# A change to a kernel

A Trainium2 kernel in raw Bass. Each change is traced through the code before it is run; then its result is given, and at the end why.

## The inputs

From the reference program:

~~~python
kernel_name = 'mk_macaron_d1_jaxref_r4_e17090'
_drawn_inputs = setup_inputs
def setup_inputs(seed: int=0):
    np.random.seed(seed)
    _w = jnp.asarray
    def _L0_attn_setup():
        import jax, jax.numpy as jnp
        import numpy as np
        H = 16
        def _alibi_slopes(n):
            start = 2.0 ** (-2.0 ** (-(np.log2(n) - 3)))
            return np.array([start * start ** i for i in range(n)], dtype=np.float32)
        key = jax.random.key(seed)
        ks = jax.random.split(key, 6)
        B, L, C = (2, 512, 256)
        scale = 0.02
        return {'q': jax.random.normal(ks[0], (B, L, C), dtype=jnp.float32), 'Wq': jax.random.normal(ks[1], (C, C), dtype=jnp.float32) * scale, 'Wk': jax.random.normal(ks[2], (C, C), dtype=jnp.float32) * scale, 'Wv': jax.random.normal(ks[3], (C, C), dtype=jnp.float32) * scale, 'Wo': jax.random.normal(ks[4], (C, C), dtype=jnp.float32) * scale, 'bo': jax.random.normal(ks[5], (C,), dtype=jnp.float32) * scale}
    _L0_attn_in = _L0_attn_setup()
    def _L0_ffn_setup():
        import jax, jax.numpy as jnp
        import numpy as np
        DIM = 256
        HIDDEN = 768
        SCALE = 1.0 / 127.0
        def _dequant(w_int, dtype):
            return w_int.astype(dtype) * jnp.asarray(SCALE, dtype)
        key = jax.random.key(seed)
        k_x, k_g, k_u, k_d = jax.random.split(key, 4)
        x = jax.random.normal(k_x, (4, 512, DIM), dtype=jnp.float32)
        w_gate = jax.random.randint(k_g, (HIDDEN, DIM), -127, 128, dtype=jnp.int32)
        w_up = jax.random.randint(k_u, (HIDDEN, DIM), -127, 128, dtype=jnp.int32)
        w_down = jax.random.randint(k_d, (DIM, HIDDEN), -127, 128, dtype=jnp.int32)
        return {'x': x, 'w_gate': w_gate, 'w_up': w_up, 'w_down': w_down}
    _L0_ffn_in = _L0_ffn_setup()
    _d = {'L0_attn_q': _L0_attn_in['q'], 'L0_attn_Wq': _L0_attn_in['Wq'], 'L0_attn_Wk': _L0_attn_in['Wk'], 'L0_attn_Wv': _L0_attn_in['Wv'], 'L0_attn_Wo': _L0_attn_in['Wo'], 'L0_attn_bo': _L0_attn_in['bo'], 'L0_ffn_w_gate': _L0_ffn_in['w_gate'], 'L0_ffn_w_up': _L0_ffn_in['w_up'], 'L0_ffn_w_down': _L0_ffn_in['w_down']}
    _x0 = _d['L0_attn_q']
    _d['L0_attn_q'] = jax.random.normal(jax.random.fold_in(jax.random.key(seed), 1), (8, 512, 256), dtype=_x0.dtype)
    del _x0
    return _d
def setup_inputs(seed=0):
    import zlib
    import numpy as np
    out = dict(_drawn_inputs(seed))
    spreads = {}
    factors = {'L0_attn_Wq': 35.652,
     'L0_attn_Wk': 35.332,
     'L0_attn_Wv': 34.73,
     'L0_attn_Wo': 34.803,
     'L0_attn_bo': 64.0}
    for name, (base, spread) in spreads.items():
        noise = np.random.default_rng([zlib.crc32(name.encode()), seed]).standard_normal(out[name].shape)
        drawn = base * np.exp(spread * noise) if base else spread * noise
        out[name] = jnp.asarray(drawn.astype(out[name].dtype))
    for name, factor in factors.items():
        out[name] = (out[name] * factor).astype(out[name].dtype)
    return out
~~~

## The kernel

This version passes the check below. Parts that the changes do not touch are left out, as marked.

~~~python
from contextlib import ExitStack
import numpy as np
import concourse.bass as bass
from concourse import mybir
F32 = mybir.dt.float32
F32R = mybir.dt.float32r
I32 = mybir.dt.int32
ALU = mybir.AluOpType
ACT = mybir.ActivationFunctionType
P = 128
B, L, C = 8, 512, 256
H, D = 16, 16
FF = 768
TT = L // P
KC = C // P
FT = FF // P
QH = 4
NQ = H // QH
STEPS = 2 * TT
LEAD = 12
SEG = 64
NSEG = L // SEG
ROW_BIAS = 4 * D
ROW_MAX = ROW_BIAS + 4 * NSEG
ROWS = ROW_MAX + 2
DEQ = float(np.float32(1.0 / 127.0))
EXACT = 4096.0
EPS = 1e-5
MAGIC = float(0x5F3759DF)
NEWTON = 3
LINKS = 3 + 3 * NEWTON
LN_OPS = TT + TT + LINKS
def slopes():
    start = 2.0 ** (-2.0 ** (-(np.log2(H) - 3)))
    return np.array([start * start ** i for i in range(H)], dtype=np.float32)
def hi_lo(a):
    a = np.asarray(a, np.float32)
    u = a.view(np.uint32)
    hi = ((u + 0x7FF + ((u >> 12) & 1)) & np.uint32(0xFFFFF000)).view(np.float32)
    return hi, a - hi
# ... lines 41 to 60 left out
    return {"q_bias": qb, "k_bias": kb, "diag_table": diag, "eye_table": np.eye(P, dtype=np.float32)}
FILLS = {
    (0, 3): "heads3_prev", (0, 4): "turn1_prev", (0, 5): "max1", (0, 6): "xt0_next", (0, 7): "xt1_next",
    (1, 0): "qk0_next", (1, 1): "qk1_next", (1, 2): "qk2_next", (1, 3): "heads0", (1, 4): "qk3_next",
    (1, 5): "max2", (1, 6): "v0_next", (1, 7): "out0_prev",
    (2, 0): "v1_next", (2, 1): "out1_prev", (2, 3): "heads1", (2, 5): "max3", (2, 6): "turn0",
    (3, 3): "heads2", (3, 5): "max0_next",
}
ALL_FILLS = list(FILLS.values())
FILLS_BEFORE = ["qk0_next", "qk1_next", "qk2_next", "qk3_next", "v0_next", "v1_next", "max0_next"]
FIRST_FILLS = [f for f in ALL_FILLS if not f.endswith("_prev")]
LAST_FILLS = [f for f in ALL_FILLS if not f.endswith("_next") or f.startswith("xt")]
TAIL_FILLS = ["heads3_prev", "turn1_prev", "out0_prev", "out1_prev"]
def fill_no(b, name):
    if isinstance(b, int):
        if b < 0:
            return FILLS_BEFORE.index(name)
        if b == 0:
            return len(FILLS_BEFORE) + FIRST_FILLS.index(name)
        if b >= B - 1:
            until = len(FILLS_BEFORE) + len(FIRST_FILLS) + (B - 2) * len(ALL_FILLS)
            if b == B - 1:
                return until + LAST_FILLS.index(name)
            return until + len(LAST_FILLS) + TAIL_FILLS.index(name)
    return b * len(ALL_FILLS) + (
        len(FILLS_BEFORE) + len(FIRST_FILLS) - len(ALL_FILLS) + ALL_FILLS.index(name))
HI_KINDS = ("xt", "qk", "turn")
def hi_no(b, name):
    def of(fills):
        return [f for f in fills if f.startswith(HI_KINDS)]
    before, firsts, mids, lasts, tails = map(of, (FILLS_BEFORE, FIRST_FILLS, ALL_FILLS, LAST_FILLS, TAIL_FILLS))
    if isinstance(b, int):
        if b < 0:
            return before.index(name)
        if b == 0:
            return len(before) + firsts.index(name)
        if b >= B - 1:
            until = len(before) + len(firsts) + (B - 2) * len(mids)
            return until + (lasts.index(name) if b == B - 1 else len(lasts) + tails.index(name))
    return b * len(mids) + (len(before) + len(firsts) - len(mids) + mids.index(name))
def build_program(nc, d_x, d_wgu, d_wdn, d_watt, d_bo, d_qb, d_kb, d_diag, d_eye, d_out):
    d_parts = nc.dram_tensor("parts_scratch", (2, P, 2 * 2 * L), F32).ap()
    with ExitStack() as ctx:
        def sem(name):
            return ctx.enter_context(nc.semaphore(name))
        cursor = [-(-nc.sbuf_base // 32) * 32]
        def sb(name, shape, dt=F32, at=None):
            size = 4 * int(np.prod(shape[1:]))
            offset = cursor[0] if at is None else at
            if at is None:
                cursor[0] += -(-size // 32) * 32
            assert offset + size <= nc.sbuf_usable_end
            return nc.alloc_sbuf_tensor_at(name, shape, dt, offset=offset)
        def here():
            return cursor[0]
# ... lines 116 to 120 left out
        wqkv = sb("wqkv", [P, 2, KC, 3 * C], F32R)
# ... lines 122 to 125 left out
        q_aug = sb("q_aug", [P, H, L], F32R)
        wgu_i = sb("wgu_i", [P, KC, 2 * FF], I32, at=here())
        wdn_i = sb("wdn_i", [P, FT, C], I32, at=here() + 4 * KC * 2 * FF)
        k_aug = sb("k_aug", [P, H, L], F32R)
        v_aug = sb("v_aug", [P, TT, H, 2 * D])
        xn = sb("xn", [P, TT, C])
        xnt = sb("xnt", [P, 2, KC, L], F32R)
        row_max = sb("row_max", [P, 2, TT, QH])
# ... lines 134 to 153 left out
        heads = sb("heads", [P, TT, C])
        att_t = sb("att_t", [P, 2, KC, L], F32R)
        max_row = sb("max_row", [2 * QH, L], F32R)
        ps = ctx.enter_context(nc.psum_tensor("ps", [P, 8, L], F32))
        scores_at, max_at, pv, misc = 0, 4, ps[:, 6, :], ps[:, 7, :]
# ... lines 159 to 165 left out
        ln_step, xn_ready = sem("ln_step"), sem("xn_ready")
# ... lines 167 to 169 left out
        filled, drained, hi_ready = sem("filled"), sem("drained"), sem("hi_ready")
        s1_done, s1_used = sem("s1_done"), sem("s1_used")
        neg_hi, neg_ready = sem("neg_hi"), sem("neg_ready")
        aug_done = [sem(f"aug_done{n}") for n in range(NQ)]
        parts_out = sem("parts_out")
        max_moved = sem("max_moved")
        st_done, exp_done, fixed = sem("st_done"), sem("exp_done"), sem("fixed")
        pv_done, heads_t_ready, den_ready, v_ready = (sem(n) for n in ("pv_done", "heads_t_ready", "den_ready", "v_ready"))
        block = ctx.enter_context(nc.Block())
        def wait(eng, s, value):
            if not (isinstance(value, int) and value <= 0):
                eng.wait_ge(s, value)
        def turns(eng, body):
            body(0)
            with eng.Fori(1, B - 1) as b:
                body(b)
            body(B - 1)
        def first(b):
            return isinstance(b, int) and b == 0
        def last(b):
            return isinstance(b, int) and b == B - 1
        def fills_of(b):
            return FIRST_FILLS if first(b) else LAST_FILLS if last(b) else ALL_FILLS
        def x_of(b, tile, n=1):
            at = b * (TT * C) + tile * C
            return x_sb[:, bass.ds(at, n * C)]
        def fill_parts(b, name):
            base = name.split("_")[0]
            seq = b + 1 if name.endswith("_next") else b - 1 if name.endswith("_prev") else b
            return seq, base[:-1], int(base[-1])
        @block.sync
        def _(sp):
# ... lines 202 to 211 left out
            def put_parts(half):
                sp.dma_start(d_parts[half], parts[:, half, :, :, :].rearrange("p a b t -> p (a b t)").bitcast(F32)
                             ).then_inc(parts_out, 16)
            def get_rows(quad, count):
                sp.wait_ge(parts_out, 16 * count)
                half = quad // 2
                these = slice(QH * (quad % 2), QH * (quad % 2 + 1))
                for rep in range(2):
                    for part in range(2):
                        for is_k, aug, r in ((0, q_aug, (2 * rep + part) * D), (1, k_aug, (2 * part + rep) * D)):
                            src = d_parts[half].rearrange("(h d) (a b t) -> d h a b t", d=D, a=2, b=2)
                            sp.dma_start(aug[r:r + D, quad * QH:(quad + 1) * QH, :].bitcast(F32),
                                         src[:, these, is_k, part, :]).then_inc(aug_done[quad], 16)
            def move_max(quad, made):
                sp.wait_ge(drained, made + 1)
                for part in range(2):
                    sp.dma_start(q_aug[ROW_MAX + part:ROW_MAX + part + 1, quad * QH:(quad + 1) * QH, :].bitcast(F32),
                                 max_row[part * QH:(part + 1) * QH, :].bitcast(F32)).then_inc(max_moved, 16)
            for half in range(2):
                sp.wait_ge(drained, fill_no(-1, f"qk{2 * half + 1}_next") + 1)
                put_parts(half)
                for quad in (2 * half, 2 * half + 1):
                    get_rows(quad, half + 1)
            move_max(0, fill_no(-1, "max0_next"))
            def turn(b):
                for n in range(NQ):
                    if n + 1 < NQ:
                        move_max(n + 1, fill_no(b, f"max{n + 1}"))
                    elif not last(b):
                        move_max(0, fill_no(b, "max0_next"))
                    if not last(b):
                        steps = STEPS + 4 if n == 0 else (n + 1) * STEPS
                        sp.wait_ge(st_done, b * (NQ * STEPS) + steps)
                        if n < 2:
                            put_parts(n)
                        get_rows(n, 2 * b + (3 if n == 0 else 4))
            turns(sp, turn)
            def store(b):
                sp.wait_ge(ffn[1]["y_used"], 2 * b + 2)
                sp.dma_start(d_out[b], x_of(b, 0, TT)).then_inc(stored, 16)
            for b in range(B):
                store(b)
            sp.wait_ge(stored, 16 * B)
        @block.gpsimd
        def _(pool):
            pool.wait_ge(w_seen, 3)
            nc.gpsimd.partition_all_reduce(w_top[:, :], w_max[:, 2:3], P, bass.bass_isa.ReduceOp.max).then_inc(w_reduced, 1)
            pool.wait_ge(w_ready, 2)
            pool.wait_ge(watt_ready, 1)
            pool.dma_start(q_aug[ROW_BIAS:ROW_MAX, :, :], d_qb).then_inc(aug_in, 16)
            pool.dma_start(k_aug[ROW_BIAS:ROWS, :, :],
                           d_kb.rearrange("r (o t) -> r o t", o=1).to_broadcast([ROWS - ROW_BIAS, H, L])
# ... lines 264 to 266 left out
            def split_hidden(w, b):
                s = ffn[w]
                for f in range(FT):
                    pool.wait_ge(s["hid_hi"], FT * b + f + 1)
                    nc.gpsimd.tensor_tensor(hid_r[:, 1, f, :], hid[:, f % 2, :], hid_r[:, 0, f, :].bitcast(F32),
                                            ALU.subtract).then_inc(s["hid_lo"], 1)
            turns(pool, lambda b: split_hidden(0, b))
            def place_v(b, quad):
                nc.gpsimd.tensor_copy(
                    v_aug[:, :, quad * QH:(quad + 1) * QH, 0:D],
                    v_new[:, :, quad * QH * D:(quad + 1) * QH * D].rearrange("p t (g d) -> p t g d", g=QH),
                ).then_inc(v_ready, 1)
            pool.wait_ge(drained, fill_no(-1, "v1_next") + 1)
            for quad in range(3):
                place_v(0, quad)
            pool.wait_ge(att_in, 16 * 2)
            def add_bo(b):
                pool.wait_ge(xn_ready, TT * (B + b) + TT)
                for tile in range(TT):
                    nc.gpsimd.tensor_tensor(x_of(b, tile), x_of(b, tile), bo[:], ALU.add).then_inc(bo_added, 1)
            add_bo(0)
            def turn(b):
                for n in range(NQ):
                    for s in range(STEPS):
                        kt, pair = s // 2, s % 2
                        g = b * (NQ * STEPS) + n * STEPS + s
                        if (n, s) == (0, 3) and not first(b):
                            pool.wait_ge(pv_done, b * (NQ * TT))
                        if (n, s) == (2, 4) and not last(b):
                            pool.wait_ge(pv_done, b * (NQ * TT) + 2 * TT)
                            pool.wait_ge(drained, fill_no(b, "v1_next") + 1)
                        if (n, s) == (3, 4) and not last(b):
                            pool.wait_ge(pv_done, b * (NQ * TT) + 3 * TT)
                        pool.wait_ge(exp_done, g + 1)
                        tile = probs[:, kt % 2, 2 * pair:2 * pair + 2, kt * P:(kt + 1) * P]
                        nc.gpsimd.tensor_tensor(tile, tile, diag[:, n * QH + 2 * pair:n * QH + 2 * pair + 2, :],
                                                ALU.mult).then_inc(fixed, 1)
                        if (n, s) == (0, 3):
                            place_v(b, 3)
                        if not last(b):
                            if (n, s) == (1, 0):
                                add_bo(b + 1)
                            if (n, s) == (2, 4):
                                place_v(b + 1, 0)
                                place_v(b + 1, 1)
                            if (n, s) == (3, 4):
                                place_v(b + 1, 2)
# ... lines 314 to 316 left out
        def _(act):
            def ffn_turn(w, b):
                s = ffn[w]
                def hidden_hi(f):
                    act.wait_ge(s["hid_ready"], FT * b + f + 1)
                    if f == 0:
                        wait(act, s["y_done"], 2 * b)
                    nc.scalar.copy(hid_r[:, 0, f, :], hid[:, f % 2, :]).then_inc(s["hid_hi"], 1)
                for f in range(FT):
                    act.wait_ge(s["gate_done"], FT * b + f + 1)
                    wait(act, s["hid_ready"], FT * b + f - 1)
                    nc.scalar.activation(gated[:, f % 2, :], ps[:, gate_at + f % 2, :], ACT.Silu, scale=DEQ
                                         ).then_inc(s["gated_ready"], 1)
                    if f >= 1:
                        hidden_hi(f - 1)
                hidden_hi(FT - 1)
                if not (w == 1 and last(b)):
                    turned(w, b + 1)
            def turned(w, b):
                s = ffn[w]
                for k in range(KC):
                    act.wait_ge(s["turned"], 2 * b + k + 1 - 2 * w)
                    nc.scalar.copy(xnt[:, 0, k, :], ps[:, turn_at + k, :]).then_inc(s["xnt_hi"], 1)
# ... lines 340 to 346 left out
            def drain(b, name):
                at = fill_no(b, name)
                seq, kind, part = fill_parts(b, name)
                if kind in ("heads", "out"):
                    return
                act.wait_ge(filled, at + 1)
                if kind == "xt":
                    nc.scalar.copy(xnt[:, 0, part, :], misc).then_inc(hi_ready, 1)
                elif kind == "qk":
                    half, is_k = part // 2, part % 2
                    if not (isinstance(seq, int) and seq == 0):
                        act.wait_ge(parts_out, 16 * 2 * seq)
                    nc.scalar.activation(parts[:, half, is_k, 0, :], misc, ACT.Copy,
                                         scale=1.0 if is_k else D ** -0.5).then_inc(hi_ready, 1)
                elif kind == "v":
                    if not (isinstance(seq, int) and seq == 0):
                        act.wait_ge(v_ready, NQ * seq)
                    nc.scalar.copy(v_new[:, 2 * part:2 * part + 2, :], misc_tiles).then_inc(drained, 1)
                elif kind == "max":
                    quad_no = seq * NQ + part
                    wait(act, max_moved, quad_no * (16 * 2))
                    nc.scalar.copy(max_row[:, :], misc[0:2 * QH, :]).then_inc(drained, 1)
                elif kind == "turn":
                    nc.scalar.copy(att_t[:, 0, part, :], misc).then_inc(hi_ready, 1)
            for name in FILLS_BEFORE:
                drain(-1, name)
            def take_heads(quad_no):
                act.wait_ge(pv_done, (quad_no + 1) * TT)
                nc.scalar.copy(heads_t[:, :], pv).then_inc(heads_t_ready, 1)
            def turn(b):
                for n in range(NQ):
                    for s in range(STEPS):
                        kt, pair = s // 2, s % 2
                        quad_no = b * NQ + n
                        g = quad_no * STEPS + s
                        act.wait_ge(st_done, g + 1)
                        wait(act, pv_done, quad_no * TT + kt - 1)
                        at = scores_at + 2 * pair
                        nc.scalar.activation(probs[:, kt % 2, 2 * pair:2 * pair + 2, :], ps[:, at:at + 2, :],
                                             ACT.Exp).then_inc(exp_done, 1)
                        if s == 2 and not (first(b) and n == 0):
                            take_heads(quad_no - 1)
                        name = FILLS.get((n, s))
                        if name in fills_of(b):
                            drain(b, name)
# ... lines 392 to 397 left out
        def _(dve):
            def ln_stats(no, b, tile):
                nc.vector.bn_stats(stats[:, tile, :], x_of(b, tile)).then_inc(ln_step, 1)
            def ln_gather(no, b):
                for tile in range(TT):
                    nc.vector.bn_aggr(mean_var[:, tile, :], stats[:, tile, :]).then_inc(ln_step, 1)
            def ln_links(no, which):
                for link in which:
                    dve.wait_ge(ln_step, no * LN_OPS + 2 * TT + link)
                    if link == 0:
                        ins = nc.vector.tensor_scalar(var[:, :], mean_var[:, :, 1], EPS, None, ALU.add)
                    elif link == 1:
                        ins = nc.vector.tensor_scalar(rstd[:, :].bitcast(I32), var[:, :].bitcast(I32), 1, None,
                                                      ALU.logical_shift_right)
                    elif link == 2:
                        ins = nc.vector.tensor_scalar(rstd[:, :].bitcast(I32), rstd[:, :].bitcast(I32), -1.0, MAGIC,
                                                      ALU.mult, ALU.add)
                    elif link % 3 == 0:
                        ins = nc.vector.scalar_tensor_tensor(newton[:, :], rstd[:, :], -0.5, rstd[:, :],
                                                             ALU.mult, ALU.mult)
                    elif link % 3 == 1:
                        ins = nc.vector.tensor_tensor(newton[:, :], newton[:, :], var[:, :], ALU.mult)
                    else:
                        ins = nc.vector.scalar_tensor_tensor(rstd[:, :], newton[:, :], 1.5, rstd[:, :],
                                                             ALU.add, ALU.mult)
                    ins.then_inc(ln_step, 1)
            def ln_apply(no, b, tiles):
                for tile in tiles:
                    dve.wait_ge(ln_step, (no + 1) * LN_OPS)
                    nc.vector.tensor_scalar(xn[:, tile, :], x_of(b, tile), mean_var[:, tile, 0:1],
                                            rstd[:, tile:tile + 1], ALU.subtract, ALU.mult).then_inc(xn_ready, 1)
            def ln_finish(no, b):
                ln_gather(no, b)
                ln_links(no, range(LINKS))
                ln_apply(no, b, range(TT))
            def stats_ready(no):
                dve.wait_ge(ln_step, no * LN_OPS + TT)
            def turned(w, b):
                s = ffn[w]
                for k in range(KC):
                    dve.wait_ge(s["xnt_hi"], 2 * b + k + 1 - 2 * w)
                    nc.vector.tensor_tensor(xnt[:, 1, k, :], ps[:, turn_at + k, :], xnt[:, 0, k, :].bitcast(F32),
                                            ALU.subtract).then_inc(s["xnt_ready"], 1)
            def ffn_turn(w, b):
                s = ffn[w]
                then = (2 * w * B + b + 1, b + 1) if not last(b) else (B, 0) if w == 0 else None
                for f in range(FT):
                    dve.wait_ge(s["gated_ready"], FT * b + f + 1)
                    dve.wait_ge(s["up_done"], FT * b + f + 1)
                    wait(dve, s["hid_lo"], FT * b + f - 1)
                    if then and f == 3:
                        stats_ready(then[0])
                        wait(dve, s["turned"], 2 * b + 2 - 2 * w)
                    nc.vector.scalar_tensor_tensor(hid[:, f % 2, :], ps[:, up_at + f % 2, :], DEQ, gated[:, f % 2, :],
                                                   ALU.mult, ALU.mult).then_inc(s["hid_ready"], 1)
                    if then and f == 2:
                        if last(b):
                            dve.wait_ge(s["y_used"], 2)
                        for tile in range(TT):
                            ln_stats(*then, tile)
                    if then and f == 3:
                        ln_finish(*then)
                if not (w == 1 and last(b)):
                    turned(w, b + 1)
                for j in range(2):
                    dve.wait_ge(s["y_done"], 2 * b + j + 1)
                    nc.vector.scalar_tensor_tensor(x_of(b, 2 * j, 2), ps[:, y_at + j, :], 0.5 * DEQ, x_of(b, 2 * j, 2),
                                                   ALU.mult, ALU.add).then_inc(s["y_used"], 1)
# ... lines 466 to 480 left out
            dve.wait_ge(w_reduced, 1)
            nc.vector.tensor_scalar(beyond[:, :], w_top[:, :], EXACT, None, ALU.is_gt).then_inc(beyond_ready, 1)
            dve.wait_ge(beyond_ready, 1)
            with dve.If(dve.value_load(beyond[0:1, 0:1], min_val=0, max_val=1) != 0):
                dve.wait_ge(w_ready, 2)
                nc.vector.tensor_copy(wgu[:], wgu_i[:]).then_inc(w_general, 1)
                nc.vector.tensor_copy(wdn[:], wdn_i[:]).then_inc(w_general, 1)
            dve.wait_ge(watt_hi, 2)
            nc.vector.tensor_tensor(wqkv[:, 1, :, :], w_att[:, :, 0:3 * C], wqkv[:, 0, :, :].bitcast(F32),
# ... lines 490 to 493 left out
                dve.wait_ge(x_in[b], 16)
            turns(dve, lambda b: ffn_turn(0, b))
            dve.wait_ge(ffn[0]["y_used"], 2 * B)
            def row_maximum(unit, i):
                u = unit[1]
                dve.wait_ge(s1_done, unit[0] + i + 1)
                nc.vector.reduce_max(row_max[:, unit[2], 2 * (u % 2) + i, u // 2:u // 2 + 1],
                                     ps[:, max_at + i, :], mybir.AxisListType.X).then_inc(s1_used, 1)
            def unit_at(b, local):
                return 2 * (b * (NQ * STEPS) + local), local % STEPS, (local // STEPS) % 2
            def negate(quad_no, slot):
                dve.wait_ge(s1_used, (quad_no + 1) * (2 * STEPS))
                m = row_max[:, slot, :, :]
                nc.vector.tensor_scalar(max_in[:, :, 0:QH].bitcast(F32R), m, -1.0, None, ALU.mult).then_inc(neg_hi, 1)
                dve.wait_ge(neg_hi, quad_no + 1)
                nc.vector.scalar_tensor_tensor(max_in[:, :, QH:2 * QH], m, -1.0, max_in[:, :, 0:QH],
                                               ALU.mult, ALU.subtract).then_inc(neg_ready, 1)
            def drain(b, name):
                at = fill_no(b, name)
                seq, kind, part = fill_parts(b, name)
                if kind in HI_KINDS:
                    dve.wait_ge(hi_ready, hi_no(b, name) + 1)
                if kind in ("xt", "turn"):
                    to = xnt if kind == "xt" else att_t
                    nc.vector.tensor_tensor(to[:, 1, part, :], misc, to[:, 0, part, :].bitcast(F32),
                                            ALU.subtract).then_inc(drained, 1)
                elif kind == "qk":
                    half, is_k = part // 2, part % 2
                    nc.vector.scalar_tensor_tensor(parts[:, half, is_k, 1, :], misc, 1.0 if is_k else D ** -0.5,
                                                   parts[:, half, is_k, 0, :].bitcast(F32),
                                                   ALU.mult, ALU.subtract).then_inc(drained, 1)
                elif kind == "heads":
                    dve.wait_ge(filled, at + 1)
                    got = misc.rearrange("p (t g d) -> p t g d", t=TT, g=QH)
                    nc.vector.reciprocal(den[:, :, :, :], got[:, :, :, D:D + 1]).then_inc(den_ready, 1)
                    dve.wait_ge(den_ready, seq * NQ + part + 1)
                    nc.vector.tensor_tensor(
                        heads[:, :, part * QH * D:(part + 1) * QH * D].rearrange("p t (g d) -> p t g d", g=QH),
                        got[:, :, :, 0:D], den[:, :, :, :].to_broadcast([P, TT, QH, D]), ALU.mult
                    ).then_inc(drained, 1)
                elif kind == "out":
                    dve.wait_ge(filled, at + 1)
                    dve.wait_ge(bo_added, TT * (seq + 1))
                    xs = x_of(seq, 2 * part, 2)
                    nc.vector.tensor_tensor(xs, misc, xs, ALU.add).then_inc(drained, 1)
            for name in FILLS_BEFORE[:-1]:
                drain(-1, name)
            for u in range(LEAD):
                for i in range(2):
                    row_maximum(unit_at(0, u), i)
                if u == STEPS - 1:
                    negate(0, 0)
            def turn(b):
                then = (2 * B, 0) if last(b) else (B + b + 1, b + 1)
                for n in range(NQ):
                    for s in range(STEPS):
                        local = n * STEPS + s
                        ahead = not (last(b) and local + LEAD >= NQ * STEPS)
                        if (n, s) == (0, 0) and last(b):
                            dve.wait_ge(drained, fill_no(1, "out1_prev") + 1)
                        if n == 0 and s < 2:
                            ln_stats(*then, 2 * s)
                        if (n, s) == (0, 2):
                            stats_ready(then[0])
                        if ahead:
                            row_maximum(unit_at(b, local + LEAD), 0)
                        if n == 0 and s < 2:
                            ln_stats(*then, 2 * s + 1)
                        if (n, s) == (0, 2):
                            ln_gather(*then)
                        elif n == 0 and 2 < s < 6:
                            ln_links(then[0], (4 * s - 12, 4 * s - 11))
                        if ahead:
                            row_maximum(unit_at(b, local + LEAD), 1)
                        if n == 0 and 2 < s < 6:
                            ln_links(then[0], (4 * s - 10, 4 * s - 9))
                        if (n, s) == (0, 5):
                            ln_apply(*then, range(TT))
                        if s == 4 and not (last(b) and n == NQ - 1):
                            negate(b * NQ + n + 1, (n + 1) % 2)
                        name = FILLS.get((n, s))
                        if name in fills_of(b):
                            drain(b, name)
            turns(dve, turn)
            for name in TAIL_FILLS:
                drain(B, name)
            dve.wait_ge(drained, fill_no(B, TAIL_FILLS[-1]) + 1)
            turns(dve, lambda b: ffn_turn(1, b))
        @block.tensor
        def _(pe):
            def matmul(out, lhs, rhs, start, stop, **k):
                return nc.tensor.matmul(out, lhs, rhs, start=start, stop=stop, **k)
            def turn_x(w, b):
                s = ffn[w]
                pe.wait_ge(xn_ready, TT * (2 * w * B + b + 1))
                if w == 1:
                    wait(pe, s["xnt_ready"], 2 * b - 2)
                else:
                    wait(pe, s["xnt_ready"], 2 * b)
# ... lines 593 to 597 left out
            def ffn_turn(w, b):
                s = ffn[w]
                if w == 0:
                    pe.wait_ge(s["xnt_ready"], 2 * b + 2)
                else:
                    wait(pe, s["xnt_ready"], 2 * b)
                either(lambda weights, r: gate_up(weights[0], r, s, b))
                if not (w == 1 and last(b)):
                    turn_x(w, b + 1)
                wait(pe, s["y_used"], 2 * b)
                either(lambda weights, r: down(weights[1], r, s, b))
            def either(products):
                with pe.If(general != 0):
                    pe.wait_ge(w_general, 2)
                    products((wgu, wdn), F32)
                with pe.Else():
                    products((wgu_r, wdn_r), F32R)
# ... lines 615 to 626 left out
            def down(weights, dtype, s, b):
                for f in range(FT):
                    for part in range(2):
                        pe.wait_ge(s["hid_lo" if part else "hid_hi"], FT * b + f + 1)
                        for t in range(TT):
                            out = ps[:, y_at + t // 2, (t % 2) * C:(t % 2 + 1) * C]
# ... lines 633 to 636 left out
                            if f == FT - 1 and part == 1 and t % 2 == 1:
                                ins.then_inc(s["y_done"], 1)
            pe.wait_ge(eye_in, 16)
            turn_x(0, 0)
            pe.wait_ge(w_ready, 2)
            pe.wait_ge(beyond_ready, 1)
            general = pe.value_load(beyond[0:1, 0:1], min_val=0, max_val=1)
            turns(pe, lambda b: ffn_turn(0, b))
            def split_products(out, lhs, lhs_at, rhs, rhs_at):
                made = [(k, a, c) for k in range(KC) for a, c in ((0, 0), (0, 1), (1, 0))]
                for k, a, c in made:
                    ins = matmul(out, lhs[:, a, k, lhs_at], rhs[:, c, k, rhs_at], (k, a, c) == made[0],
                                 (k, a, c) == made[-1])
                return ins
            def fill(b, name):
                at = fill_no(b, name)
                seq, kind, part = fill_parts(b, name)
                wait(pe, drained, at)
                if kind == "xt":
                    pe.wait_ge(xn_ready, TT * (B + seq + 1))
                    for t in range(TT):
                        ins = nc.tensor.transpose(misc[:, t * P:(t + 1) * P], xn[:, t, part * P:(part + 1) * P], eye[:])
                elif kind == "qk":
                    w0 = (part % 2) * C + (part // 2) * P
                    ins = split_products(misc, wqkv, slice(w0, w0 + P), xnt, slice(0, L))
                elif kind == "v":
                    for t in range(2):
                        tok = (2 * part + t) * P
                        ins = split_products(misc_tiles[:, t, :], xnt, slice(tok, tok + P), wqkv, slice(2 * C, 3 * C))
                elif kind == "max":
                    pe.wait_ge(neg_ready, seq * NQ + part + 1)
                    for t in range(TT):
                        ins = nc.tensor.transpose(misc[0:2 * QH, t * P:(t + 1) * P], max_in[:, t, :], eye[:])
                elif kind == "heads":
                    pe.wait_ge(heads_t_ready, seq * NQ + part + 1)
                    for t in range(TT):
                        ins = nc.tensor.transpose(misc[:, t * P:(t + 1) * P], heads_t[:, t * P:(t + 1) * P], eye[:])
                elif kind == "turn":
                    for t in range(TT):
                        ins = nc.tensor.transpose(misc[:, t * P:(t + 1) * P], heads[:, t, part * P:(part + 1) * P], eye[:])
                elif kind == "out":
                    for t in range(2):
                        tok = (2 * part + t) * P
                        ins = split_products(misc_tiles[:, t, :], att_t, slice(tok, tok + P), wo, slice(0, C))
                ins.then_inc(filled, 1)
            def scores_for_max(b, local, i):
                quad, u = (local // STEPS) % NQ, local % STEPS
                seq = b + local // (NQ * STEPS)
                h = quad * QH + u // 2
                if u == 0 and i == 0:
                    pe.wait_ge(aug_done[quad], (seq + 1) * (16 * 8))
                tile = 2 * (b * (NQ * STEPS) + local) + i
                wait(pe, s1_used, tile - 1)
                t = 2 * (u % 2) + i
                matmul(ps[:, max_at + i, :], q_aug[0:ROW_MAX, h, t * P:(t + 1) * P], k_aug[0:ROW_MAX, h, :],
                       True, True).then_inc(s1_done, 1)
            def weigh_values(quad_no, quad, kt, seq):
                pe.wait_ge(fixed, quad_no * STEPS + 2 * kt + 2)
                if kt == 0:
                    pe.wait_ge(v_ready, seq * NQ + quad + 1)
                    wait(pe, heads_t_ready, quad_no)
                for g in range(QH):
                    ins = matmul(pv[32 * g:32 * g + 32, :], v_aug[:, kt, quad * QH + g, :], probs[:, kt % 2, g, :],
                                 kt == 0, kt == TT - 1, skip_group_check=True)
                ins.then_inc(pv_done, 1)
            pe.wait_ge(ffn[0]["xnt_ready"], 2 * (B + 1))
            pe.wait_ge(ffn[0]["hid_ready"], FT * B)
            pe.wait_ge(ffn[0]["y_used"], 2 * B)
            pe.wait_ge(aug_in, 16 * 2)
            pe.wait_ge(watt_ready, 2)
            for name in FILLS_BEFORE[:-1]:
                fill(-1, name)
            for u in range(LEAD):
                for i in range(2):
                    scores_for_max(0, u, i)
            fill(-1, FILLS_BEFORE[-1])
            def turn(b):
                for n in range(NQ):
                    for s in range(STEPS):
                        kt, pair = s // 2, s % 2
                        quad_no = b * NQ + n
                        g = quad_no * STEPS + s
                        if s == 0:
                            pe.wait_ge(max_moved, (quad_no + 1) * (16 * 2))
                        wait(pe, exp_done, g - 1)
                        for i in range(2):
                            h = n * QH + 2 * pair + i
                            ins = matmul(ps[:, scores_at + 2 * pair + i, :], k_aug[0:ROWS, h, kt * P:(kt + 1) * P],
                                         q_aug[0:ROWS, h, :], True, True)
                        ins.then_inc(st_done, 1)
                        local = n * STEPS + s
                        ahead = not (last(b) and local + LEAD >= NQ * STEPS)
                        if ahead:
                            scores_for_max(b, local + LEAD, 0)
                        if s == 1 and not (first(b) and n == 0):
                            weigh_values(quad_no - 1, (n - 1) % NQ, TT - 1, b)
                        if s in (3, 5, 7):
                            weigh_values(quad_no, n, (s - 3) // 2, b)
                        name = FILLS.get((n, s))
                        if name in fills_of(b):
                            fill(b, name)
                        if ahead:
                            scores_for_max(b, local + LEAD, 1)
            turns(pe, turn)
            weigh_values(B * NQ - 1, NQ - 1, TT - 1, B - 1)
            for name in TAIL_FILLS:
                fill(B, name)
            pe.wait_ge(drained, fill_no(B, TAIL_FILLS[-1]) + 1)
            turns(pe, lambda b: ffn_turn(1, b))
def kernel(**inputs):
    import concourse.bacc as bacc
    from concourse.bass_utils import run_bass_kernel_spmd
    def laid(a):
        return np.ascontiguousarray(a)
# ... lines 751 to 761 left out
    args = [nc.dram_tensor(n, a.shape, mybir.dt.from_np(a.dtype), kind="ExternalInput").ap() for n, a in arrays.items()]
    args.append(nc.dram_tensor("x_out", (B, P, TT * C), F32, kind="ExternalOutput").ap())
# ... lines 764 to 767 left out
~~~

## The check

Each version is built for the chip and then run in the instruction-level simulator with its race detector on. The run must end, and the outputs must be finite and agree with the reference within bounds. A version can fail by a data race, a semaphore race, a deadlock, NaN or inf, wrong values, a read of memory that it has not written, or a refusal by the build. The simulator fills memory that was never written with NaN and refuses most reads of bytes that still belong to an earlier tile. The race detector takes semaphore waits and drains, with what follows from them, as order. Queue order serves between TensorE's matmuls and transposes, except in the row-tile case below; on another engine it does not order a compute instruction's write after an earlier compute instruction's read, whatever the distance. It also counts as data races, when nothing orders them, two engines on one PSUM bank and 32-partition quadrant, reads included; two matmuls from different row tiles of one tiling mode into one bank and quadrant; and two Pool instructions in which different Q7 cores both read or both write the same 16 partitions, the cores being counted from each operand's start partition. A wait on an engine's compute instruction covers its earlier compute instructions. Most reads of SBUF or PSUM bytes last written under another tensor's name are refused, padding included.

## Change 1, to the kernel above

~~~diff
--- before.py
+++ after.py
@@ -17,7 +17,6 @@
 QH = 4
 NQ = H // QH
 STEPS = 2 * TT
-LEAD = 12
 SEG = 64
 NSEG = L // SEG
 ROW_BIAS = 4 * D
@@ -61,10 +60,10 @@
     return {"q_bias": qb, "k_bias": kb, "diag_table": diag, "eye_table": np.eye(P, dtype=np.float32)}
 FILLS = {
     (0, 3): "heads3_prev", (0, 4): "turn1_prev", (0, 5): "max1", (0, 6): "xt0_next", (0, 7): "xt1_next",
-    (1, 0): "qk0_next", (1, 1): "qk1_next", (1, 2): "qk2_next", (1, 3): "heads0", (1, 4): "qk3_next",
-    (1, 5): "max2", (1, 6): "v0_next", (1, 7): "out0_prev",
-    (2, 0): "v1_next", (2, 1): "out1_prev", (2, 3): "heads1", (2, 5): "max3", (2, 6): "turn0",
-    (3, 3): "heads2", (3, 5): "max0_next",
+    (1, 0): "qk0_next", (1, 1): "qk1_next", (1, 3): "heads0", (1, 4): "qk2_next", (1, 5): "max2",
+    (1, 6): "qk3_next",
+    (2, 0): "out0_prev", (2, 1): "v0_next", (2, 3): "heads1", (2, 5): "max3", (2, 6): "v1_next",
+    (3, 0): "out1_prev", (3, 2): "turn0", (3, 3): "heads2", (3, 5): "max0_next",
 }
 ALL_FILLS = list(FILLS.values())
 FILLS_BEFORE = ["qk0_next", "qk1_next", "qk2_next", "qk3_next", "v0_next", "v1_next", "max0_next"]
@@ -84,6 +83,28 @@
             return until + len(LAST_FILLS) + TAIL_FILLS.index(name)
     return b * len(ALL_FILLS) + (
         len(FILLS_BEFORE) + len(FIRST_FILLS) - len(ALL_FILLS) + ALL_FILLS.index(name))
+WEIGHT_SCORES, WEIGHT_VALUES = 2, 4.4
+WEIGHTS = {"heads": 2, "max": 2, "turn": 2, "xt": 2, "qk": 6, "v": 6, "out": 6}
+MAX_TILES = 2 * NQ * STEPS
+MAX_LEAD = 28
+def spread_tiles():
+    weights = []
+    for n in range(NQ):
+        for s in range(STEPS):
+            half = WEIGHTS[FILLS[n, s].split("_")[0][:-1]] / 2 if (n, s) in FILLS else 0
+            weights.append((WEIGHT_SCORES, half, half, WEIGHT_VALUES if s % 2 else 0))
+    whole, done, made, out = sum(map(sum, weights)), 0.0, 0, []
+    for step in weights:
+        counts = []
+        for w in step:
+            done += w
+            until = int(MAX_TILES * done / whole + 1e-6)
+            counts.append(until - made)
+            made = until
+        out.append(counts)
+    assert made == MAX_TILES
+    return out
+TILES_AT = spread_tiles()
 HI_KINDS = ("xt", "qk", "turn")
 def hi_no(b, name):
     def of(fills):
@@ -240,10 +261,10 @@
                     elif not last(b):
                         move_max(0, fill_no(b, "max0_next"))
                     if not last(b):
-                        steps = STEPS + 4 if n == 0 else (n + 1) * STEPS
-                        sp.wait_ge(st_done, b * (NQ * STEPS) + steps)
                         if n < 2:
+                            sp.wait_ge(drained, fill_no(b, f"qk{2 * n + 1}_next") + 1)
                             put_parts(n)
+                        sp.wait_ge(st_done, b * (NQ * STEPS) + (n + 1) * STEPS)
                         get_rows(n, 2 * b + (3 if n == 0 else 4))
             turns(sp, turn)
             def store(b):
@@ -292,7 +313,7 @@
                         g = b * (NQ * STEPS) + n * STEPS + s
                         if (n, s) == (0, 3) and not first(b):
                             pool.wait_ge(pv_done, b * (NQ * TT))
-                        if (n, s) == (2, 4) and not last(b):
+                        if (n, s) == (3, 0) and not last(b):
                             pool.wait_ge(pv_done, b * (NQ * TT) + 2 * TT)
                             pool.wait_ge(drained, fill_no(b, "v1_next") + 1)
                         if (n, s) == (3, 4) and not last(b):
@@ -306,7 +327,7 @@
                         if not last(b):
                             if (n, s) == (1, 0):
                                 add_bo(b + 1)
-                            if (n, s) == (2, 4):
+                            if (n, s) == (3, 0):
                                 place_v(b + 1, 0)
                                 place_v(b + 1, 1)
                             if (n, s) == (3, 4):
@@ -494,13 +515,17 @@
                 dve.wait_ge(x_in[b], 16)
             turns(dve, lambda b: ffn_turn(0, b))
             dve.wait_ge(ffn[0]["y_used"], 2 * B)
-            def row_maximum(unit, i):
-                u = unit[1]
-                dve.wait_ge(s1_done, unit[0] + i + 1)
-                nc.vector.reduce_max(row_max[:, unit[2], 2 * (u % 2) + i, u // 2:u // 2 + 1],
-                                     ps[:, max_at + i, :], mybir.AxisListType.X).then_inc(s1_used, 1)
-            def unit_at(b, local):
-                return 2 * (b * (NQ * STEPS) + local), local % STEPS, (local // STEPS) % 2
+            def row_maxima(b, start, stop):
+                for k in range(start, stop):
+                    tile = k + MAX_LEAD
+                    if last(b) and tile >= MAX_TILES:
+                        return
+                    quad, u = tile // (2 * STEPS), tile % (2 * STEPS)
+                    dve.wait_ge(s1_done, b * MAX_TILES + tile + 1)
+                    nc.vector.reduce_max(row_max[:, quad % 2, u % TT, u // TT:u // TT + 1],
+                                         ps[:, max_at + u % 2, :], mybir.AxisListType.X).then_inc(s1_used, 1)
+                    if u == 2 * STEPS - 1:
+                        negate(b * NQ + quad, quad % 2)
             def negate(quad_no, slot):
                 dve.wait_ge(s1_used, (quad_no + 1) * (2 * STEPS))
                 m = row_max[:, slot, :, :]
@@ -538,39 +563,33 @@
                     nc.vector.tensor_tensor(xs, misc, xs, ALU.add).then_inc(drained, 1)
             for name in FILLS_BEFORE[:-1]:
                 drain(-1, name)
-            for u in range(LEAD):
-                for i in range(2):
-                    row_maximum(unit_at(0, u), i)
-                if u == STEPS - 1:
-                    negate(0, 0)
+            row_maxima(0, -MAX_LEAD, 0)
             def turn(b):
                 then = (2 * B, 0) if last(b) else (B + b + 1, b + 1)
+                made = 0
                 for n in range(NQ):
                     for s in range(STEPS):
                         local = n * STEPS + s
-                        ahead = not (last(b) and local + LEAD >= NQ * STEPS)
                         if (n, s) == (0, 0) and last(b):
                             dve.wait_ge(drained, fill_no(1, "out1_prev") + 1)
                         if n == 0 and s < 2:
                             ln_stats(*then, 2 * s)
                         if (n, s) == (0, 2):
                             stats_ready(then[0])
-                        if ahead:
-                            row_maximum(unit_at(b, local + LEAD), 0)
+                        count = sum(TILES_AT[local])
+                        row_maxima(b, made, made + (count + 1) // 2)
                         if n == 0 and s < 2:
                             ln_stats(*then, 2 * s + 1)
                         if (n, s) == (0, 2):
                             ln_gather(*then)
                         elif n == 0 and 2 < s < 6:
                             ln_links(then[0], (4 * s - 12, 4 * s - 11))
-                        if ahead:
-                            row_maximum(unit_at(b, local + LEAD), 1)
+                        row_maxima(b, made + (count + 1) // 2, made + count)
+                        made += count
                         if n == 0 and 2 < s < 6:
                             ln_links(then[0], (4 * s - 10, 4 * s - 9))
                         if (n, s) == (0, 5):
                             ln_apply(*then, range(TT))
-                        if s == 4 and not (last(b) and n == NQ - 1):
-                            negate(b * NQ + n + 1, (n + 1) % 2)
                         name = FILLS.get((n, s))
                         if name in fills_of(b):
                             drain(b, name)
@@ -642,54 +661,62 @@
             pe.wait_ge(beyond_ready, 1)
             general = pe.value_load(beyond[0:1, 0:1], min_val=0, max_val=1)
             turns(pe, lambda b: ffn_turn(0, b))
-            def split_products(out, lhs, lhs_at, rhs, rhs_at):
-                made = [(k, a, c) for k in range(KC) for a, c in ((0, 0), (0, 1), (1, 0))]
-                for k, a, c in made:
-                    ins = matmul(out, lhs[:, a, k, lhs_at], rhs[:, c, k, rhs_at], (k, a, c) == made[0],
-                                 (k, a, c) == made[-1])
+            def split_products(out, lhs, lhs_at, rhs, rhs_at, halves=range(KC)):
+                for k in halves:
+                    for a, c in ((0, 0), (0, 1), (1, 0)):
+                        ins = matmul(out, lhs[:, a, k, lhs_at], rhs[:, c, k, rhs_at], (k, a, c) == (0, 0, 0),
+                                     (k, a, c) == (KC - 1, 1, 0))
                 return ins
-            def fill(b, name):
+            def fill(b, name, halves=(0, 1)):
                 at = fill_no(b, name)
                 seq, kind, part = fill_parts(b, name)
-                wait(pe, drained, at)
+                tiles = [t for half in halves for t in (2 * half, 2 * half + 1)]
+                if halves[0] == 0:
+                    wait(pe, drained, at)
                 if kind == "xt":
-                    pe.wait_ge(xn_ready, TT * (B + seq + 1))
-                    for t in range(TT):
+                    if halves[0] == 0:
+                        pe.wait_ge(xn_ready, TT * (B + seq + 1))
+                    for t in tiles:
                         ins = nc.tensor.transpose(misc[:, t * P:(t + 1) * P], xn[:, t, part * P:(part + 1) * P], eye[:])
                 elif kind == "qk":
                     w0 = (part % 2) * C + (part // 2) * P
-                    ins = split_products(misc, wqkv, slice(w0, w0 + P), xnt, slice(0, L))
+                    ins = split_products(misc, wqkv, slice(w0, w0 + P), xnt, slice(0, L), halves)
                 elif kind == "v":
-                    for t in range(2):
+                    for t in halves:
                         tok = (2 * part + t) * P
                         ins = split_products(misc_tiles[:, t, :], xnt, slice(tok, tok + P), wqkv, slice(2 * C, 3 * C))
                 elif kind == "max":
-                    pe.wait_ge(neg_ready, seq * NQ + part + 1)
-                    for t in range(TT):
+                    if halves[0] == 0:
+                        pe.wait_ge(neg_ready, seq * NQ + part + 1)
+                    for t in tiles:
                         ins = nc.tensor.transpose(misc[0:2 * QH, t * P:(t + 1) * P], max_in[:, t, :], eye[:])
                 elif kind == "heads":
-                    pe.wait_ge(heads_t_ready, seq * NQ + part + 1)
-                    for t in range(TT):
+                    if halves[0] == 0:
+                        pe.wait_ge(heads_t_ready, seq * NQ + part + 1)
+                    for t in tiles:
                         ins = nc.tensor.transpose(misc[:, t * P:(t + 1) * P], heads_t[:, t * P:(t + 1) * P], eye[:])
                 elif kind == "turn":
-                    for t in range(TT):
+                    for t in tiles:
                         ins = nc.tensor.transpose(misc[:, t * P:(t + 1) * P], heads[:, t, part * P:(part + 1) * P], eye[:])
                 elif kind == "out":
-                    for t in range(2):
+                    for t in halves:
                         tok = (2 * part + t) * P
                         ins = split_products(misc_tiles[:, t, :], att_t, slice(tok, tok + P), wo, slice(0, C))
-                ins.then_inc(filled, 1)
-            def scores_for_max(b, local, i):
-                quad, u = (local // STEPS) % NQ, local % STEPS
-                seq = b + local // (NQ * STEPS)
-                h = quad * QH + u // 2
-                if u == 0 and i == 0:
-                    pe.wait_ge(aug_done[quad], (seq + 1) * (16 * 8))
-                tile = 2 * (b * (NQ * STEPS) + local) + i
-                wait(pe, s1_used, tile - 1)
-                t = 2 * (u % 2) + i
-                matmul(ps[:, max_at + i, :], q_aug[0:ROW_MAX, h, t * P:(t + 1) * P], k_aug[0:ROW_MAX, h, :],
-                       True, True).then_inc(s1_done, 1)
+                if halves[-1] == 1:
+                    ins.then_inc(filled, 1)
+            def scores_for_max(b, start, stop):
+                for k in range(start, stop):
+                    tile = k + MAX_LEAD
+                    if last(b) and tile >= MAX_TILES:
+                        return
+                    quad, u = (tile // (2 * STEPS)) % NQ, tile % (2 * STEPS)
+                    seq = b + tile // MAX_TILES
+                    h, t = quad * QH + u // TT, u % TT
+                    if u == 0:
+                        pe.wait_ge(aug_done[quad], (seq + 1) * (16 * 8))
+                    wait(pe, s1_used, b * MAX_TILES + tile - 1)
+                    matmul(ps[:, max_at + u % 2, :], q_aug[0:ROW_MAX, h, t * P:(t + 1) * P], k_aug[0:ROW_MAX, h, :],
+                           True, True).then_inc(s1_done, 1)
             def weigh_values(quad_no, quad, kt, seq):
                 pe.wait_ge(fixed, quad_no * STEPS + 2 * kt + 2)
                 if kt == 0:
@@ -706,11 +733,10 @@
             pe.wait_ge(watt_ready, 2)
             for name in FILLS_BEFORE[:-1]:
                 fill(-1, name)
-            for u in range(LEAD):
-                for i in range(2):
-                    scores_for_max(0, u, i)
+            scores_for_max(0, -MAX_LEAD, 0)
             fill(-1, FILLS_BEFORE[-1])
             def turn(b):
+                made = 0
                 for n in range(NQ):
                     for s in range(STEPS):
                         kt, pair = s // 2, s % 2
@@ -724,19 +750,16 @@
                             ins = matmul(ps[:, scores_at + 2 * pair + i, :], k_aug[0:ROWS, h, kt * P:(kt + 1) * P],
                                          q_aug[0:ROWS, h, :], True, True)
                         ins.then_inc(st_done, 1)
-                        local = n * STEPS + s
-                        ahead = not (last(b) and local + LEAD >= NQ * STEPS)
-                        if ahead:
-                            scores_for_max(b, local + LEAD, 0)
-                        if s == 1 and not (first(b) and n == 0):
-                            weigh_values(quad_no - 1, (n - 1) % NQ, TT - 1, b)
-                        if s in (3, 5, 7):
-                            weigh_values(quad_no, n, (s - 3) // 2, b)
                         name = FILLS.get((n, s))
-                        if name in fills_of(b):
-                            fill(b, name)
-                        if ahead:
-                            scores_for_max(b, local + LEAD, 1)
+                        for piece, count in enumerate(TILES_AT[n * STEPS + s]):
+                            if piece in (1, 2) and name in fills_of(b):
+                                fill(b, name, (piece - 1,))
+                            elif piece == 3 and s == 1 and not (first(b) and n == 0):
+                                weigh_values(quad_no - 1, (n - 1) % NQ, TT - 1, b)
+                            elif piece == 3 and s in (3, 5, 7):
+                                weigh_values(quad_no, n, (s - 3) // 2, b)
+                            scores_for_max(b, made, made + count)
+                            made += count
             turns(pe, turn)
             weigh_values(B * NQ - 1, NQ - 1, TT - 1, B - 1)
             for name in TAIL_FILLS:
~~~

### Trace

1. Hunks, in order.
 - `LEAD` is removed. `FILLS` is reordered: qk2 to (1,4), qk3 to (1,6), out0 to (2,0), v0 to (2,1), v1 to (2,6), out1 to (3,0), turn0 to (3,2).
 - `spread_tiles`/`TILES_AT` give four tile counts per step. `MAX_LEAD` is 28 tiles.
 - SP: `put_parts(n)` waits `drained` for qk1/qk3; `get_rows` waits `st_done` (n+1)*8.
 - Pool: the v wait and `place_v(b+1, 0/1)` move from (2,4) to (3,0).
 - DVE: `row_maxima` over tile ranges touches `row_max`, PSUM banks 4/5, `s1_done`/`s1_used`, and calls `negate` at u = 15.
 - PE: `split_products` and `fill` work in halves (bank 7, `filled`); `scores_for_max` takes ranges; the turn interleaves four pieces.

2. Table. Scores weigh 64, values 16*4.4 = 70.4, fills 8+8+4+4+24+12+12 = 72, so whole = 206.4 and one tile costs 3.225. Cumulative weight per quad end: 43.6, 105.2, 160.8, 206.4. The last sum gives 64, which the assert wants. `FILLS[n, s].split("_")[0][:-1]` yields keys that `WEIGHTS` holds. Dictionary order equals step order, so `fill_no` and `hi_no` still number fills in execution order.

3. Where key tiles fall (tile = k+28):
 - k=3 (tile 31, end of quad 1): (0,3), where weight reaches 13.4.
 - k=4 (tile 32): the next tile, so not before (0,3).
 - k=19 (tile 47): (1,2), at 66.0. k=20 (tile 48): (1,3), at 68.0.
 - k=35 (tile 63): (2,1), at 118.2. k=36 (tile 64): (2,1), at 121.2.
 - k=51 (tile 79): (3,0), at 168.8. k=52 (tile 80): (3,1), at 175.2.

 An early point stands to be tested: is every negation made before its max fill? max1 is at (0,5), max2 (1,5), max3 (2,5), max0_next (3,5). All four come later than k=3, 19, 35, 51.

4. Indices and counts. The preamble makes tiles 0..27. Turn 0 makes 28..91, where 64..91 belong to sequence 1. Turn 1 starts at tile 28 of its own base, global 92, which is contiguous. In the last turn k stops at 35 on both engines by `tile >= MAX_TILES`. For tile 79 in turn b, quad = 4 and `negate(b * NQ + 4, 0)` waits `s1_used` at (4b+5)*16 = 64b+80, exactly the count then. `u % TT`, `u // TT` cover 4 rows by 4 heads, in `row_max` and in `t`, `h` alike.

5. Banks 4 and 5. PE waits `b * MAX_TILES + tile - 1`, so tile-2, the last user of that bank, has been reduced. Tile 2 waits 1; tiles 0 and 1 skip legally. DVE waits tile+1 before reading. PE writes bank 4 while DVE may read bank 5: no collision.

6. Does a WAR open on DVE in `row_max` or `max_in`, where queue order is no help? `negate(q)` reads slot q%2, and quad q+2 rewrites it. The path is `neg_ready`, PE's max fill q, a later PE tile, `s1_done`, DVE. It needs fill q before the first tile of quad q+2:
 - q=0: max0 at the previous (3,5), or in the preamble before turn 0, against k=4.
 - q=1: (0,5) against (1,3).
 - q=2: (1,5) against (2,1).
 - q=3: (2,5) against (3,1).

 For `max_in`, `negate(q+1)` follows the `s1_done` of a tile after fill q: (0,3) after the previous (3,5), (1,2) after (0,5), (2,1) after (1,5), (3,0) after (2,5). A wait on a PE instruction covers the earlier transposes. Ordered.

7. aug rows. Quad 0 of the next sequence is first read at (2,1). `get_rows(0)` needs qk1 drained, filled at (1,1), and 8 steps of `st_done`. Quad 1 is read at (3,1), needing qk3 (1,6) and 16 steps. Quad 2 at the next (0,3) needs 24; quad 3 at the next (1,3) needs 32. SP's earlier `move_max` waits are on fills already passed. No cycle. The overwrite is safe: the `st_done` for quad n's last step covers PE's earlier score and maximum matmuls of that quad.

8. Does dropping `st_done` before `put_parts` expose `d_parts`? `put_parts(0)` follows drained qk1, whose fill at (1,1) comes after PE waited `aug_done[1]` at the prior (3,1) and `aug_done[0]` at (2,1). In the first turn those waits were in the preamble. `put_parts(1)` follows qk3's fill at (1,6), after `aug_done[2]` at tile 32 and `aug_done[3]` at (1,3). Earlier readers are therefore complete. The `parts` source is finished too: DVE waits `hi_ready` before its drain, so `drained` covers both halves. ACT's next write waits `16 * 2 * seq`. `get_rows(0)` waits `parts_out` before the second put is issued, so the two puts' increments do not mix.

9. Pool. v1 fills at (2,6) and ACT drains it in that step, needing `v_ready` 4(b+1), reached by `place_v(b, 3)` at (0,3). Pool at (3,0) waits `pv_done` 16b+8 (quad 1's last, at (2,1)) and that drain. The quad 0 values are first used at the next (0,3), waiting 4(b+1)+1. Quad 2 stays at (3,4). No circular wait; v_aug's readers are covered.

10. Moved fills. xnt is read by qk and v until (2,6) and rewritten at the next (0,6), after `filled`. turn0 at (3,2) writes `att_t` part 0 after out1_prev at (3,0) has read it; ACT's wait on `filled` covers those matmuls. turn0 reads heads 0 and 1, drained at (1,3) and (2,3). The last turn's DVE wait on out1_prev of turn 1 still covers both out halves of sequence 0.

11. Split fills. Piece 1 runs half 0 with its waits, piece 2 half 1 with `filled`. For qk, k=0 starts and k=1 ends one group in bank 7. The matmuls in between go to banks 4/5. The Trainium skill's PSUM page says `first_mm` clears only the bank holding its output, so the open sum survives. For v and out, each half is a whole group; t=1 clears t=0's bits but not its data, and t=0 needs no more adds. The transposes here accumulate nothing.

12. Does interleaving deadlock? Between halves PE may wait on `s1_used`. DVE does all of a step's reductions before that step's `drain`, so it never waits on `filled` ahead of them. DVE's reductions placed after `weigh_values` need `fixed` only through step s-1's predecessor set: at s=3, count 2, from exps 0 and 1. At s=3 the heads fill now precedes the weighing; it needs `take_heads` at s=2, fed by `pv_done` from s=1. DVE's drain then waits `filled` of a fill that needs no later exp.

13. LN on DVE: links keep their `ln_step` waits. `ln_apply` at (0,5) precedes xt0 at (0,6). Rewriting `xn` follows `s1_done` waits later than the last xt1.

14. Partly hidden lines do not touch the new loops visibly; whether another use of `LEAD` remains there cannot be read. The riskiest new access is the earlier `put_parts(1)` over `d_parts[1]`, closed by `sp.wait_ge(drained, fill_no(b, f"qk{2 * n + 1}_next") + 1)` with PE's `aug_done[3]` wait at (1,3). No fault was found; the forecast is a pass.

Verdict before the run: it passes the check (chance of passing: 86 in 100).

### Result

The version passed the check.

## Why change 1 passed

A near version deadlocked:

~~~text
DeadlockException: Deadlock detected!
simulate(): machine quiescent with 55 timeline(s) still parked — deadlock:
  core 0 I-149: parked on SemWait { wait: SyncWait { sync_type: semaphore, id: 149, ant_name: Some("drained"), wait_mode: sem_ge_imm, wait_value: Some(8), wait_reg: None }, receive_overhead_ns: 0 }
  core 0 I-2159: parked on SemWait { wait: SyncWait { sync_type: semaphore, id: 151, ant_name: Some("s1_done"), wait_mode: sem_ge_imm, wait_value: Some(32), wait_reg: None }, receive_overhead_ns: 7 }
[cut]
~~~

From that version to this one:

~~~diff
--- before.py
+++ after.py
@@ -18,5 +18,4 @@
 NQ = H // QH
 STEPS = 2 * TT
-LEAD = 12
 SEG = 64
 NSEG = L // SEG
@@ -88,5 +87,5 @@
 WEIGHTS = {"heads": 2, "max": 2, "turn": 2, "xt": 2, "qk": 6, "v": 6, "out": 6}
 MAX_TILES = 2 * NQ * STEPS
-MAX_LEAD = 2 * LEAD
+MAX_LEAD = 28
 def spread_tiles():
     weights = []
~~~

The place that could most easily have broken is PE's order inside step (0, 5). There `fill(b, "max1", (0,))` runs `pe.wait_ge(neg_ready, seq * NQ + part + 1)`, which is 2 in sequence 0, before that piece's `scores_for_max`. DVE makes that increment in `negate` only after tile 31, quad 1's last tile. So tile 31 must be issued before the wait.

A tile costs 206.4 / 64 = 3.225. With `MAX_LEAD = 28`, tile 31 is k = 3 and is due at weight 12.9. The schedule reaches 13.4 in the second piece of (0, 3), two steps early.

In the near version `MAX_LEAD` is 24, so tile 31 is k = 7, due at 25.8. The weight reaches exactly 25.8 in the second piece of (0, 5). That is the piece whose fill waits first, so PE waits for a negation that needs the tile behind it.

The message fits. `s1_done` 32 is DVE's wait for tile 31, and `drained` 8 is very likely `move_max` for max1, whose fill number is 7. PE's own wait is not in the printed part, so it is likely rather than shown. The rule comes from the code: one queue waits for what its own later instruction must start. Under either lead the later quads' tiles come ahead of their fills.

On a chip. No chip run of this version is shown, and a pass in the simulator leaves that open.

The trace in hindsight. Step 3 decided it: it places k = 3 at (0,3) and asks whether each negation precedes its max fill at (0,5), (1,5), (2,5) and (3,5). Recounted, k = 3, 19, 35 and 51 fall at (0,3), (1,2), (2,1) and (3,0), as stated.

It did not measure how thin the margin is: four tiles less lead deadlocks. Step 14 named `put_parts(1)` the riskiest access, while the near version's run points to the max1 fill. Step 14's doubt about a remaining use of `LEAD` in lines left out is settled by the build and run: none stopped them.

To carry over. When work is redistributed by weight along one engine's queue, find for each wait in that queue the last tile its signal depends on, and check that this tile is issued in an earlier piece, including where a weight lands exactly on the boundary.
